# Transposing the quantised FFN intermediate with a DMA on the SP queue instead of TensorE, with the tile loop fully unrolled

A Trainium2 kernel in raw Bass, reviewed for correctness before it was run.

## The reference

~~~python
import numpy as np
import jax
import jax.numpy as jnp
def _softmax(x, axis=-1):
    return jax.nn.softmax(x, axis=axis)
def _gelu(x):
    return jax.nn.gelu(x, approximate=True)
def _silu(x):
    return jax.nn.silu(x)
def _sigmoid(x):
    return jax.nn.sigmoid(x)
def _layernorm(x, axis=-1, eps=1e-05):
    m = jnp.mean(x, axis=axis, keepdims=True)
    v = jnp.var(x, axis=axis, keepdims=True)
    return (x - m) / jnp.sqrt(v + eps)
def _scatter_add(tgt, idx, src, axis=0):
    return tgt.at[idx].add(src)
def _segment_sum(src, seg, n):
    return jax.ops.segment_sum(src, seg, n)
kernel_name = 'mk_adaln_ffn_d1_seqx_r8_feb0cd'
def setup_inputs(seed: int=0):
    np.random.seed(seed)
    _w = jnp.asarray
    def _rec_inputs():
        import jax
        import jax.numpy as jnp
        _rk = jax.random.key(seed)
        x = -0.0003929 + 0.9999 * jax.random.normal(jax.random.fold_in(_rk, 1), (64, 32, 512), jnp.float32)
        _lenS = 32 - jax.random.randint(jax.random.fold_in(_rk, 7), (64,), 0, max(1, 32 // 4) + 1, jnp.int32)
        _lenS2 = 32 - jax.random.randint(jax.random.fold_in(_rk, 8), (64,), 0, max(1, 32 // 4) + 1, jnp.int32)
        itok_B_8_3872 = jax.random.randint(jax.random.fold_in(_rk, 11), (64,), 8, 3873, jnp.int32)
        return (x, itok_B_8_3872)
    x, itok_B_8_3872 = _rec_inputs()
    def _L0_cond_setup():
        import math
        import jax, jax.numpy as jnp
        import numpy as np
        H, N, B, L = (32, 64, 16, 512)
        DT_MIN, DT_MAX = (0.001, 0.1)
        def _get_kernel(log_dt, C, log_A_real, A_imag, length):
            Cc = C[..., 0] + 1j * C[..., 1]
            dt = jnp.exp(log_dt)
            A = -jnp.exp(log_A_real) + 1j * A_imag
            dtA = A * dt[:, None]
            P = dtA[:, :, None] * jnp.arange(length, dtype=jnp.float32)
            Cs = Cc * (jnp.exp(dtA) - 1.0) / A
            K = 2.0 * jnp.einsum('hn,hnl->hl', Cs, jnp.exp(P)).real
            return K
        key = jax.random.key(seed)
        ks = jax.random.split(key, 6)
        u = jax.random.normal(ks[0], (B, H, L), dtype=jnp.float32)
        length = jax.random.randint(ks[1], (B,), 0, L)
        log_dt = jax.random.uniform(ks[2], (H,), dtype=jnp.float32) * (math.log(DT_MAX) - math.log(DT_MIN)) + math.log(DT_MIN)
        C = jax.random.normal(ks[3], (H, N, 2), dtype=jnp.float32)
        log_A_real = jnp.log(0.5 * jnp.ones((H, N), dtype=jnp.float32))
        A_imag = math.pi * jnp.broadcast_to(jnp.arange(N, dtype=jnp.float32), (H, N))
        D = jax.random.normal(ks[4], (H,), dtype=jnp.float32)
        return {'u': u, 'length': length, 'log_dt': log_dt, 'C': C, 'log_A_real': log_A_real, 'A_imag': A_imag, 'D': D}
    _L0_cond_all = _L0_cond_setup()
    _L0_cond_in = {k: v for k, v in _L0_cond_all.items() if k in ('log_dt', 'C', 'log_A_real', 'A_imag', 'D')}
    del _L0_cond_all
    def _L0_ffn_setup():
        import jax, jax.numpy as jnp
        import numpy as np
        import math
        SQRT7 = math.sqrt(7.0)
        EPS = 1e-05
        def int4_quant(x):
            beta = jnp.mean(jnp.abs(x), axis=-1, keepdims=True)
            x_q = jnp.clip(jnp.round(x * SQRT7 / (beta + EPS)), -8, 7)
            return x_q * (beta * SQRT7) / SQRT7
        def int8_quant(x):
            gamma = jnp.max(jnp.abs(x), axis=-1, keepdims=True)
            x_q = jnp.clip(jnp.round(x * 127.0 / (gamma + EPS)), -128, 127)
            return x_q * gamma / 127.0
        def bitlinear(x, w, scale):
            w_mean = jnp.mean(jnp.abs(w))
            w_q = jnp.clip(jnp.round(w / (w_mean + EPS)), -1.0, 1.0)
            w_eff = w_q * w_mean * scale
            return jnp.einsum('...i,oi->...o', x, w_eff)
        key = jax.random.key(seed)
        ks = jax.random.split(key, 4)
        H, I = (512, 1376)
        B, S = (2, 256)
        x = jax.random.normal(ks[0], (B, S, H), dtype=jnp.float32)
        w_gate = jax.random.uniform(ks[1], (I, H), jnp.float32, -1.0, 1.0) / np.sqrt(H)
        w_up = jax.random.uniform(ks[2], (I, H), jnp.float32, -1.0, 1.0) / np.sqrt(H)
        w_down = jax.random.uniform(ks[3], (H, I), jnp.float32, -1.0, 1.0) / np.sqrt(I)
        ones = jnp.ones((1,), jnp.float32)
        return {'x': x, 'w_gate': w_gate, 'w_up': w_up, 'w_down': w_down, 's_gate': ones, 's_up': ones, 's_down': ones}
    _L0_ffn_all = _L0_ffn_setup()
    _L0_ffn_in = {k: v for k, v in _L0_ffn_all.items() if k in ('w_gate', 'w_up', 'w_down', 's_gate', 's_up', 's_down')}
    del _L0_ffn_all
    return {'x': x, 'itok_B_8_3872': itok_B_8_3872, 'L0_cond_log_dt': _L0_cond_in['log_dt'], 'L0_cond_C': _L0_cond_in['C'], 'L0_cond_log_A_real': _L0_cond_in['log_A_real'], 'L0_cond_A_imag': _L0_cond_in['A_imag'], 'L0_cond_D': _L0_cond_in['D'], 'L0_ffn_w_gate': _L0_ffn_in['w_gate'], 'L0_ffn_w_up': _L0_ffn_in['w_up'], 'L0_ffn_w_down': _L0_ffn_in['w_down'], 'L0_ffn_s_gate': _L0_ffn_in['s_gate'], 'L0_ffn_s_up': _L0_ffn_in['s_up'], 'L0_ffn_s_down': _L0_ffn_in['s_down']}
def reference(x, itok_B_8_3872, L0_cond_log_dt, L0_cond_C, L0_cond_log_A_real, L0_cond_A_imag, L0_cond_D, L0_ffn_w_gate, L0_ffn_w_up, L0_ffn_w_down, L0_ffn_s_gate, L0_ffn_s_up, L0_ffn_s_down):
    import jax
    import jax.numpy as jnp
    def _L0_cond_ref(u, length, log_dt, C, log_A_real, A_imag, D):
        import math
        import jax, jax.numpy as jnp
        import numpy as np
        H, N, B, L = (32, 64, 16, 512)
        DT_MIN, DT_MAX = (0.001, 0.1)
        def _get_kernel(log_dt, C, log_A_real, A_imag, length):
            Cc = C[..., 0] + 1j * C[..., 1]
            dt = jnp.exp(log_dt)
            A = -jnp.exp(log_A_real) + 1j * A_imag
            dtA = A * dt[:, None]
            P = dtA[:, :, None] * jnp.arange(length, dtype=jnp.float32)
            Cs = Cc * (jnp.exp(dtA) - 1.0) / A
            K = 2.0 * jnp.einsum('hn,hnl->hl', Cs, jnp.exp(P)).real
            return K
        Bq, Hq, Lq = u.shape
        mask = (jnp.arange(Lq) < length[:, None]).astype(u.dtype)
        u_m = u * mask[:, None, :]
        kernel = _get_kernel(log_dt, C, log_A_real, A_imag, Lq)
        n = 2 * Lq
        k_f = jnp.fft.rfft(kernel, n=n)
        u_f = jnp.fft.rfft(u_m, n=n)
        y = jnp.fft.irfft(u_f * k_f, n=n)[..., :Lq]
        y = y + u_m * D[:, None]
        return y * mask[:, None, :]
    def _L0_ffn_ref(x, w_gate, w_up, w_down, s_gate, s_up, s_down):
        import jax, jax.numpy as jnp
        import numpy as np
        import math
        SQRT7 = math.sqrt(7.0)
        EPS = 1e-05
        def int4_quant(x):
            beta = jnp.mean(jnp.abs(x), axis=-1, keepdims=True)
            x_q = jnp.clip(jnp.round(x * SQRT7 / (beta + EPS)), -8, 7)
            return x_q * (beta * SQRT7) / SQRT7
        def int8_quant(x):
            gamma = jnp.max(jnp.abs(x), axis=-1, keepdims=True)
            x_q = jnp.clip(jnp.round(x * 127.0 / (gamma + EPS)), -128, 127)
            return x_q * gamma / 127.0
        def bitlinear(x, w, scale):
            w_mean = jnp.mean(jnp.abs(w))
            w_q = jnp.clip(jnp.round(w / (w_mean + EPS)), -1.0, 1.0)
            w_eff = w_q * w_mean * scale
            return jnp.einsum('...i,oi->...o', x, w_eff)
        xq = int4_quant(x)
        gate = bitlinear(xq, w_gate, s_gate)
        up = bitlinear(xq, w_up, s_up)
        gate = jnp.square(jax.nn.relu(gate))
        inter = int8_quant(up * gate)
        return bitlinear(inter, w_down, s_down)
    x = x + _L0_ffn_ref(_L0_cond_ref(x, itok_B_8_3872, L0_cond_log_dt, L0_cond_C, L0_cond_log_A_real, L0_cond_A_imag, L0_cond_D), L0_ffn_w_gate, L0_ffn_w_up, L0_ffn_w_down, L0_ffn_s_gate, L0_ffn_s_up, L0_ffn_s_down)
    return x
_drawn_inputs = setup_inputs
def setup_inputs(seed=0):
    import zlib
    import numpy as np
    out = dict(_drawn_inputs(seed))
    spreads = {'L0_cond_log_A_real': (-0.6931471824645996, 0.2)}
    factors = {}
    for name, (base, spread) in spreads.items():
        noise = np.random.default_rng([zlib.crc32(name.encode()), seed]).standard_normal(out[name].shape)
        drawn = base * np.exp(spread * noise) if base else spread * noise
        out[name] = jnp.asarray(drawn.astype(out[name].dtype))
    for name, factor in factors.items():
        out[name] = (out[name] * factor).astype(out[name].dtype)
    return out
~~~

## The kernel before

This version passed the check below.

Parts that the change does not touch are left out, as marked.

~~~python
from contextlib import ExitStack
import concourse.bass as bass
from concourse import mybir
P = 128
ALU = mybir.AluOpType
ACT = mybir.ActivationFunctionType
AX = mybir.AxisListType
BF16 = mybir.dt.bfloat16
F32 = mybir.dt.float32
I32 = mybir.dt.int32
I16 = mybir.dt.int16
ROUND = 1.5 * 2.0 ** 23
EPS = 1e-5
SQRT7 = 7.0 ** 0.5
LOG2E = 1.4426950408889634
LN2_HI, LN2_LO = 0.693145751953125, 1.42860677e-06
TWO_PI = (6.28125, 0.0019352436065673828, 6.3618434e-08)
HALF_PI = 1.5707963267948966
def adaln_ffn(nc, x, length, log_dt, C, log_A_real, A_imag, Dskip,
              w_gate, w_up, w_down, s_gate, s_up, s_down, out):
    B, H, L = x.shape
    N = log_A_real.shape[1]
    I = w_gate.shape[0]
    assert B * 2 == P and L == 4 * P and N * 2 == P and w_gate.shape[1] == L
    T = B * H // P
    KB = L // P
    IB = -(-I // P)
    IR = I - (IB - 1) * P
    HG = H // 2
    JB = 32
    JA = L // JB
    CH = [(0, 416), (416, 512), (928, I - 928)]
    NC = len(CH)
    IG = -(-IB // 2)
    SPLIT = 6
    IT_SPLIT = 6
    k_back = nc.dram_tensor("k_back", [H, L + P], F32, kind="Internal")
    with ExitStack() as ctx:
        def sb(name, shape, dt=F32):
            return ctx.enter_context(nc.sbuf_tensor(name, shape, dt))
        def psum(name):
            return ctx.enter_context(nc.psum_tensor(name, [P, 512], F32))
        def sem(name):
            return ctx.enter_context(nc.semaphore(name))
# ... lines 45 to 51 left out
        DOWN_ACT, DOWN_DVE = (0, 2, 4), (1, 3, 5)
        COPY_ACT, COPY_DVE = (5, 7, 9, 11), (0, 1, 2, 3, 4, 6, 8, 10)
# ... lines 54 to 91 left out
        w_int = [sb("int_gate", [P, IB, L], I16), sb("int_up", [P, IB, L], I16),
                 sb("int_down", [P, KB, I], I16)]
        w_bits = [t[:].bitcast(BF16) for t in w_int]
        gate_t = sb("gate_t", [P, KB, I], BF16)
        up_t = sb("up_t", [P, KB, I], BF16)
        down_t = sb("down_t", [P, IB, L], BF16)
        wsum = sb("wsum", [P, 3, 2])
        weps = sb("weps", [P, 3])
# ... lines 100 to 113 left out
        yinv = sb("yinv", [P, 1])
        yscale = sb("yscale", [P, 1])
        beta = [sb(f"beta{p}", [P, 1]) for p in range(2)]
        gu_scale = [sb(f"gu_scale{p}", [P, 2]) for p in range(2)]
        q_t = [sb(f"q_t{p}", [P, KB, P], BF16) for p in range(2)]
        g2 = [sb(f"g2_{p}", [P, 512]) for p in range(2)]
        inter = sb("inter", [P, I])
        imax = sb("imax", [P, NC])
        gamma = sb("gamma", [P, 1])
        gam127 = sb("gam127", [P, 1])
        iscale = sb("iscale", [P, 1])
        oscale = [sb(f"oscale{p}", [P, 1]) for p in range(2)]
        inter_q = sb("inter_q", [P, I], I16)
        i_t = sb("i_t", [P, IB, P], BF16)
        o_sb = [sb(f"o_sb{p}", [P, L]) for p in range(2)]
        y_low = y_r[:].bitcast(BF16)[:, ::2]
        pt = [inter[:, i * HG * JB // 2:(i + 1) * HG * JB // 2] for i in range(4)]
        steps_i = o_sb[0][:].bitcast(I32)
        par_loaded = sem("par_loaded")
        d_loaded = sem("d_loaded")
        dve_summed = sem("dve_summed")
        rest_loaded = sem("rest_loaded")
        w_loaded = [[sem(f"w_loaded{m}{i}") for i in range(2)] for m in range(3)]
        x_loaded = [sem(f"x_loaded{p}") for p in range(2)]
        res_loaded = [sem(f"res_loaded{p}") for p in range(2)]
# ... lines 139 to 166 left out
        xt_turned = sem("xt_turned")
        xt_copied = sem("xt_copied")
        conv_done = sem("conv_done")
        y_masked = sem("y_masked")
        y_summed = sem("y_summed")
        yscale_ready = sem("yscale_ready")
        y_rounded = sem("y_rounded")
        q_turned = sem("q_turned")
        q_copied = sem("q_copied")
        gu_done = sem("gu_done")
        relu_done = sem("relu_done")
        g2_ready = sem("g2_ready")
        inter_ready = sem("inter_ready")
        inter_quant = sem("inter_quant")
        last_quant = sem("last_quant")
        it_turned = sem("it_turned")
        it_act_copied = sem("it_act_copied")
        it_dve_copied = sem("it_dve_copied")
        down_done = sem("down_done")
        out_ready = sem("out_ready")
        def wait(eng, s, v):
            if not isinstance(v, int) or v > 0:
                eng.wait_ge(s, v)
        def weight_part(m, i):
            first, n = (SPLIT * P, I) if m == 2 else (SPLIT, IB)
            cut = slice(0, first) if i == 0 else slice(first, n)
            return (slice(None), slice(None), cut) if m == 2 else (slice(None), cut, slice(None))
        def in_dram(t, tile, half):
            return t[:, bass.ds(2 * tile + half, 1), :].rearrange("b h s -> b (h s)")
        def half_rows(half):
            return slice(half * B, (half + 1) * B)
        LOOP0, LOOP1 = 2, T - 2
        def iterations(eng, body, last=T):
            for m in range(LOOP0):
                body(m, m // 2, m % 2, m)
            with eng.Fori(LOOP0 // 2, LOOP1 // 2) as i:
                for p in range(2):
                    body(2 * i + p, i, p, None)
            for m in range(LOOP1, last + 1):
                body(m, m // 2, m % 2, m)
        def inner_blocks(k):
            m, g = k // IG, k % IG
            c0, c1 = 2 * g * P, min((2 * g + 2) * P, I)
            bank = wt_ps[k % 4][:].bitcast(I16).rearrange("p (k c) -> p k c", k=KB)
            return (gate_t, up_t)[m][:, :, c0:c1], bank[:, :, 0:c1 - c0]
        def down_blocks(g):
            c, bank = 2 * g, down_bank(g)[:].bitcast(I16)
            if c < IB - 1:
                return down_t[:, c:c + 2, :], bank.rearrange("p (c o) -> p c o", c=2)
            return down_t[0:IR, c, :], bank[0:IR, 0:L]
        PAR_LOADS, REST_LOADS = 5, 5
        K_EARLY = 4
        K_PARTS = [(0, 0, K_EARLY), (0, K_EARLY, HG), (1, 0, HG)]
        block = ctx.enter_context(nc.Block())
        @block.sync
        def _(sp):
# ... lines 223 to 226 left out
            ):
                sp.dma_start(dst, src).then_inc(par_loaded, 16)
            def load_x(tile, p):
                for half in range(2):
                    sp.dma_start(x_in[p][half_rows(half), :], in_dram(x, tile, half)).then_inc(x_loaded[p], 16)
            def load_inner(m, w):
                full = w[0:(IB - 1) * P, :].rearrange("(c p) k -> p c k", p=P)
                sp.dma_start(raw[m][:, 0:SPLIT, :], full[:, 0:SPLIT, :]).then_inc(w_loaded[m][0], 16)
                sp.dma_start(raw[m][:, SPLIT:IB - 1, :], full[:, SPLIT:, :]).then_inc(w_loaded[m][1], 16)
                sp.dma_start(raw[m][0:IR, IB - 1, :], w[(IB - 1) * P:I, :]).then_inc(w_loaded[m][1], 16)
            load_inner(0, w_gate)
            load_x(0, 0)
# ... lines 239 to 241 left out
            for i in range(2):
                s = weight_part(2, i)
                sp.dma_start(raw[2][s], down_rows[s]).then_inc(w_loaded[2][i], 16)
            sp.wait_ge(zeros_ready, 1)
            for g in range(2):
                heads = k_back.ap()[g * HG:(g + 1) * HG]
                sp.dma_start(heads[:, L:L + P], zeros[:]).then_inc(k_zeroed, 16)
            def load_toep(tile, p):
                src = bass.AP(k_back, (2 * tile) * (L + P), [[1, P], [L + P, 2], [1, L]])
                sp.dma_start(toep[p][:], src).then_inc(toep_loaded[p], 16)
            def store_k(i):
                g, h0, h1 = K_PARTS[i]
                sp.wait_ge(k_ready, i + 1)
                dst = k_back.ap()[g * HG + h0:g * HG + h1, 0:L].rearrange("h (a b) -> a h b", b=JB)
                sp.dma_start(dst, k_sb[32 * i:32 * i + JA, h0:h1, :]).then_inc(k_stored[i], 16)
            store_k(0)
            sp.wait_ge(k_zeroed, 32)
            sp.wait_ge(k_stored[0], 16)
            load_toep(0, 0)
            load_toep(1, 1)
            store_k(1)
            store_k(2)
            sp.wait_ge(k_stored[1], 16)
            sp.wait_ge(k_stored[2], 16)
            def body(m, j, p, k):
                n = m + 2
                if k is None or k < T - 2:
                    sp.wait_ge(xt_turned, n - 1)
                    load_x(n, p)
                    sp.wait_ge(conv_done, n - 1)
                    load_toep(n, p)
                if k is None or k >= 2:
                    sp.wait_ge(out_ready, m - 1)
                    for half in range(2):
                        sp.dma_start(in_dram(out, m - 2, half), o_sb[p][half_rows(half), :]).then_inc(stored[p], 16)
                if k is None or k < T:
                    for half in range(2):
                        sp.dma_start(x_res[p][half_rows(half), :], in_dram(x, m, half)).then_inc(res_loaded[p], 16)
            iterations(sp, body, T + 1)
            for p in range(2):
                sp.wait_ge(stored[p], 32 * (T // 2))
        @block.gpsimd
        def _(pool):
# ... lines 285 to 321 left out
        def _(pe):
# ... lines 323 to 328 left out
            def mean(m):
                if m < 2:
                    pe.wait_ge(w_summed, 2 * (m + 1))
                else:
                    pe.wait_ge(w_summed, 5)
                    pe.wait_ge(dve_summed, 1)
                wait(pe, winv_ready, m)
                for i in range(2):
                    mm = pe.matmul(down_ps[:, m:m + 1], averaging[:], wsum[:, m, i:i + 1],
                                   start=(i == 0), stop=(i == 1))
                mm.then_inc(w_mean_ps, 1)
            def xt(n, j, p):
                pe.wait_ge(x_loaded[p], 32 * (j + 1))
                wait(pe, xt_copied, n)
                wait(pe, it_act_copied, n - 2)
                for i in range(KB):
                    mm = pe.transpose(tr_act_ps[:, i * P:(i + 1) * P], x_in[p][:, i * P:(i + 1) * P], ident[:])
                mm.then_inc(xt_turned, 1)
            def conv(n, j, p):
                pe.wait_ge(xt_copied, n + 1)
                pe.wait_ge(toep_loaded[p], 16 * (j + 1))
                wait(pe, y_masked, n)
                for i in range(KB):
                    for half in range(2):
                        mm = pe.matmul(conv_ps[half * B:(half + 1) * B, 0:L - i * P],
                                       x_t[:, i, half * B:(half + 1) * B], toep[p][:, half, i * P:L],
                                       start=(i == 0), stop=(i == KB - 1))
                mm.then_inc(conv_done, 1)
            def qt(n):
                pe.wait_ge(y_rounded, n + 1)
                wait(pe, q_copied, n)
                wait(pe, it_dve_copied, n - 1)
                for i in range(KB):
                    mm = pe.transpose(tr_dve_ps[:, i * P // 2:(i + 1) * P // 2].bitcast(BF16),
                                      y_low[:, i * P:(i + 1) * P], ident_bf[:])
                mm.then_inc(q_turned, 1)
            def copied(k):
                if k in COPY_ACT:
                    pe.wait_ge(w_act_copied, COPY_ACT.index(k) + 1)
                else:
                    pe.wait_ge(w_dve_copied, COPY_DVE.index(k) + 1)
            def turn_inner(m, g0, groups):
                for g in groups:
                    k = g0 + g
                    pe.wait_ge(w_rounded[m][0 if 2 * g + 2 <= SPLIT else 1], 1)
                    if k >= 4:
                        copied(k - 4)
                    bank = wt_ps[k % 4][:].bitcast(BF16).rearrange("p (k c) -> p k c", k=KB)
                    for c in range(2 * g, min(2 * g + 2, IB)):
                        r = P if c < IB - 1 else IR
                        o = (c - 2 * g) * P
                        for i in range(KB):
# ... lines 381 to 383 left out
            def turn_down(g):
                pe.wait_ge(w_rounded[2][0 if 2 * g + 2 <= SPLIT else 1], 1)
                if g in DOWN_DVE:
                    pe.wait_ge(y_masked, 3)
                    wait(pe, down_dve_copied, DOWN_DVE.index(g))
                else:
                    wait(pe, down_act_copied, DOWN_ACT.index(g))
                bank = down_bank(g)[:].bitcast(BF16).rearrange("p (c o) -> p c o", c=2)
                for c in range(2 * g, min(2 * g + 2, IB)):
                    r = P if c < IB - 1 else IR
                    for i in range(KB):
                        mm = pe.transpose(bank[0:r, c - 2 * g, i * P:(i + 1) * P],
                                          w_bits[2][:, i, c * P:c * P + r], ident_bf[:])
                mm.then_inc(down_turned, 1)
            def keep_clock(n):
                for _ in range(n):
                    pe.matmul(conv_ps[:], ident_bf[:], steps[:, 0:L // 2].bitcast(BF16), start=True, stop=True)
# ... lines 401 to 420 left out
            mm.then_inc(k_summed, 1)
            keep_clock(4)
            turn_inner(0, 0, range(3, IG))
            turn_inner(1, IG, range(0, 3))
            keep_clock(3)
            conv(0, 0, 0)
            xt(1, 0, 1)
# ... lines 428 to 431 left out
            def products(m, p, c, k):
                c0, cn = CH[c]
                bank = (NC * p + c) % 2
                pe.wait_ge(q_copied, m + 1)
                if k == 0:
                    pe.wait_ge(w_dve_copied, len(COPY_DVE))
                    pe.wait_ge(w_act_copied, len(COPY_ACT) if c else COPY_ACT.index(IG + 1) + 1)
                wait(pe, relu_done, NC * m + c - 1)
                wait(pe, inter_ready, NC * m + c - 1)
                for i in range(KB):
                    pe.matmul(gate_ps[bank][:, 0:cn], q_t[p][:, i, :], gate_t[:, i, c0:c0 + cn],
                              start=(i == 0), stop=(i == KB - 1))
                    mm = pe.matmul(up_ps[bank][:, 0:cn], q_t[p][:, i, :], up_t[:, i, c0:c0 + cn],
                                   start=(i == 0), stop=(i == KB - 1))
                mm.then_inc(gu_done, 1)
            def turn_inter(m, k):
                if k == T:
                    pe.wait_ge(y_masked, T)
                    keep_clock(8)
                    pe.wait_ge(last_quant, 1)
                else:
                    pe.wait_ge(inter_quant, m)
                pe.wait_ge(xt_copied, m + 2 if k is None else min(k + 2, T))
                for c in range(IT_SPLIT):
                    mm = pe.transpose(tr_act_ps[:, c * P // 2:(c + 1) * P // 2].bitcast(BF16),
                                      inter_q[:, c * P:(c + 1) * P].bitcast(BF16), ident_bf[:])
                mm.then_inc(it_turned, 1)
                if k == T:
                    pe.wait_ge(inter_quant, m)
                pe.wait_ge(q_copied, m + 1 if k is None else min(k + 1, T))
                for c in range(IT_SPLIT, IB):
                    r = P if c < IB - 1 else IR
                    o = (c - IT_SPLIT) * P // 2
                    mm = pe.transpose(tr_dve_ps[0:r, o:o + P // 2].bitcast(BF16),
                                      inter_q[:, c * P:c * P + r].bitcast(BF16), ident_bf[:])
                mm.then_inc(it_turned, 1)
            def down(m, k):
                pe.wait_ge(it_act_copied, m)
                if k == 1:
                    pe.wait_ge(down_act_copied, len(DOWN_ACT))
                    pe.wait_ge(down_dve_copied, len(DOWN_DVE))
                wait(pe, out_ready, m - 1)
                for c in range(IB):
                    if c == IT_SPLIT:
                        pe.wait_ge(it_dve_copied, m)
                    r = P if c < IB - 1 else IR
                    mm = pe.matmul(down_ps[:], i_t[0:r, c, :], down_t[0:r, c, :],
                                   start=(c == 0), stop=(c == IB - 1))
                mm.then_inc(down_done, 1)
            def body(m, j, p, k):
                if k is None or k < T:
                    products(m, p, 0, k)
                if k is None or k >= 1:
                    turn_inter(m, k)
                if k == 1:
                    turn_down(0)
                if k is None or k < T:
                    products(m, p, 1, k)
                    if k == 0:
                        mean(2)
                    if k == 1:
                        turn_down(1)
                    products(m, p, 2, k)
                    if k == 1:
                        turn_down(2)
                if k is None or k < T - 2:
                    xt(m + 2, j + 1, p)
                if k == 1:
# ... lines 500 to 502 left out
                    turn_down(5)
                if k is None or k >= 1:
                    down(m, k)
                if k is None or (k < T - 1 and k != 1):
                    qt(m + 1)
                if k is None or k < T - 2:
                    conv(m + 2, j + 1, p)
            iterations(pe, body)
        @block.scalar
        def _(act):
            def weight_sum(m, i):
                act.wait_ge(w_loaded[m][i], 16 if m == 2 or i == 0 else 32)
                nc.scalar.activation(w_bits[m][weight_part(m, i)], raw[m][weight_part(m, i)], ACT.Abs,
                                     accum_out=wsum[:, m, i:i + 1]).then_inc(w_summed, 1)
            def weight_round(m, i):
                act.wait_ge(winv_ready, m + 1)
                cut = weight_part(m, i)
                nc.scalar.activation(w_int[m][cut], raw[m][cut], ACT.Copy,
                                     scale=winv[:, m:m + 1]).then_inc(w_rounded[m][i], 1)
            def weight_copy(k):
                act.wait_ge(w_turned, k + 1)
                dst, src = inner_blocks(k)
                nc.scalar.activation(dst, src, ACT.Sign).then_inc(w_act_copied, 1)
            def down_copy(g):
                act.wait_ge(down_turned, g + 1)
                dst, src = down_blocks(g)
                nc.scalar.activation(dst, src, ACT.Sign).then_inc(down_act_copied, 1)
            def xt_copy(n):
                act.wait_ge(xt_turned, n + 1)
                nc.scalar.copy(x_t[:].rearrange("p k t -> p (k t)"), tr_act_ps[:]).then_inc(xt_copied, 1)
            def y_sum(n, p):
                act.wait_ge(y_masked, n + 1)
                wait(act, q_turned, n)
                nc.scalar.activation(y_r[:], y[:], ACT.Abs, accum_out=ysum[p][:]).then_inc(y_summed, 1)
            def y_round(n):
                act.wait_ge(yscale_ready, n + 1)
                nc.scalar.activation(y_r[:], y[:], ACT.Identity, bias=round_col[:],
                                     scale=yscale[:]).then_inc(y_rounded, 1)
            for g in range(2):
                act.dma_start(ldt_in[:, g:g + 1],
                              log_dt[g * HG:(g + 1) * HG].rearrange("(h a) -> h a", a=1)).then_inc(par_loaded, 16)
            act.wait_ge(zeros_ready, 2)
            for i in range(3):
                g, h0, h1 = K_PARTS[i]
                last = 32 * i + JA - 1
                act.dma_start(d_tail[last:last + 1, h0:h1, JB - 1],
                              Dskip[g * HG + h0:g * HG + h1].rearrange("(a h) -> a h", a=1),
                              allow_slow_non_contiguous=True).then_inc(d_loaded, 16)
            act.wait_ge(dve_consts, 1)
            nc.scalar.activation(warm[:], round_col[:], ACT.Abs)
            weight_sum(0, 0)
# ... lines 554 to 567 left out
            def body(m, j, p, k):
                def relu_square(c):
                    cn = CH[c][1]
                    bank = (NC * p + c) % 2
                    act.wait_ge(gu_done, NC * m + c + 1)
                    wait(act, inter_ready, NC * m + c - 1)
                    nc.scalar.activation(g2[bank][:, 0:cn], gate_ps[bank][:, 0:cn], ACT.Relu,
                                         scale=gu_scale[p][:, 0:1]).then_inc(relu_done, 1)
                    act.wait_ge(relu_done, NC * m + c + 1)
                    nc.scalar.activation(g2[bank][:, 0:cn], g2[bank][:, 0:cn],
                                         ACT.Square).then_inc(g2_ready, 1)
                if k is None or k < T:
                    act.wait_ge(yscale_ready, m + 1)
                    relu_square(0)
                if k is None or k < T - 1:
                    y_sum(m + 1, 1 - p)
                if k == 1:
                    down_copy(0)
                if k is None or k >= 1:
                    act.wait_ge(it_turned, 2 * m - 1)
                    nc.scalar.copy(i_t[:, 0:IT_SPLIT, :].rearrange("p c t -> p (c t)"),
                                   tr_act_ps[:, 0:IT_SPLIT * P // 2].bitcast(I16)).then_inc(it_act_copied, 1)
                if k is None or k < T:
                    relu_square(1)
                if k is None or k < T - 1:
                    y_round(m + 1)
                if k is None or k < T:
                    relu_square(2)
                if k == 1:
                    down_copy(2)
                if k is None or k < T - 2:
                    xt_copy(m + 2)
                if k == 0:
                    weight_round(2, 0)
                if k == 1:
                    down_copy(4)
            iterations(act, body)
        @block.vector
        def _(dve):
            v = nc.vector
            count = [0]
            def mark(ins):
                ins.then_inc(dve_step, 1)
                count[0] += 1
                return count[0]
            def after(n):
                dve.wait_ge(dve_step, n)
            def step(ins):
                after(mark(ins))
            v.memset(f[:, :, :, 0], 0.0)
            v.memset(round_col[:], ROUND)
            for m in range(2):
                v.memset(raw[m][IR:P, IB - 1, :], 0.0)
            v.memset(averaging[:], 1.0 / (I * L)).then_inc(dve_consts, 1)
            v.memset(zeros[:], 0.0).then_inc(zeros_ready, 1)
            v.memset(d_tail[:], 0.0).then_inc(zeros_ready, 1)
            dve.wait_ge(pool_consts, 3)
            v.tensor_copy(steps[:], steps_i)
            v.tensor_copy(ident_bf[:], ident[:]).then_inc(ident_ready, 1)
            dve.wait_ge(par_loaded, 16 * PAR_LOADS)
            v.tensor_copy(par_in[:, 2], c_in[:, :, :, 0])
            v.tensor_copy(par_in[:, 3], c_in[:, :, :, 1])
            v.tensor_copy(par_in[:, 4], ldt_in[:].rearrange("h (g a) -> h g a", a=1).broadcast_to([HG, 2, N])
                          ).then_inc(par_packed, 1)
            dve.wait_ge(par_turned, 1)
            v.tensor_copy(par[:].rearrange("p i h -> p (i h)"), tr_act_ps[:, 0:5 * HG]).then_inc(par_copied, 1)
            dve.wait_ge(par_copied, 1)
            FACT = [1.0]
            for d in range(1, 8):
# ... lines 637 to 643 left out
            n = mark(v.scalar_tensor_tensor(out=r, in0=k, scalar=-LN2_LO, in1=r, op0=ALU.mult, op1=ALU.add))
            ni = mark(v.tensor_scalar(i, k, 128.0, 127.0, ALU.min, ALU.add))
            after(n)
            n = mark(v.tensor_scalar(q, r, 1.0 / FACT[7], None, ALU.mult))
# ... lines 648 to 741 left out
            v.scalar_tensor_tensor(out=f[:, 1, :, 1], in0=em[:], scalar=1.0, in1=tz[:, 1],
                                   op0=ALU.add, op1=ALU.mult).then_inc(cs_inputs, 1)
            dve.wait_ge(cs_inputs, 1)
            def double(k, n, heads):
                fr, fi = f[:, 0, 0:heads, 1:n + 1], f[:, 1, 0:heads, 1:n + 1]
# ... lines 747 to 757 left out
            def weight_mean(m, step):
                dve.wait_ge(w_mean_ps, m + 1)
                v.tensor_copy(wscale[:, m:m + 1], down_ps[:, m:m + 1])
                step(v.tensor_scalar(weps[:, m:m + 1], down_ps[:, m:m + 1], EPS, None, ALU.add))
                v.reciprocal(winv[:, m:m + 1], weps[:, m:m + 1]).then_inc(winv_ready, 1)
            k = 1
            while k < JB:
                double(k, k, 2 * HG if k < JA else HG)
                k *= 2
                if k == 8:
                    weight_mean(0, step)
            dve.wait_ge(cs_ready, 1)
            csr, csi = (cs[:, c].rearrange("p (h a) -> p h a", a=1).broadcast_to([P, HG, JA]) for c in range(2))
            ar, ai = f[:, 0, HG:2 * HG, 0:JA], f[:, 1, HG:2 * HG, 0:JA]
# ... lines 772 to 785 left out
            def weight_copy(k):
                dve.wait_ge(w_turned, k + 1)
                dst, src = inner_blocks(k)
                v.tensor_scalar(dst, src, -1.0, 1.0, ALU.max, ALU.min).then_inc(w_dve_copied, 1)
            def weight_round(m, i):
                cut = weight_part(m, i)
                v.tensor_scalar(w_int[m][cut], raw[m][cut], winv[:, m:m + 1], None,
                                ALU.mult).then_inc(w_rounded[m][i], 1)
            def down_copy(g):
                dve.wait_ge(down_turned, g + 1)
                dst, src = down_blocks(g)
                v.tensor_scalar(dst, src, -1.0, 1.0, ALU.max, ALU.min).then_inc(down_dve_copied, 1)
            def y_mask(n):
                dve.wait_ge(conv_done, n + 1)
                v.scalar_tensor_tensor(out=y[:], in0=steps[:], scalar=lens[:], in1=conv_ps[:, ::-1],
                                       op0=ALU.is_lt, op1=ALU.mult).then_inc(y_masked, 1)
            def y_scale(n, p, step):
                dve.wait_ge(y_summed, n + 1)
                v.tensor_scalar(beta[p][:], ysum[p][:], 1.0 / L, None, ALU.mult)
                step(v.tensor_scalar(ybe[:], ysum[p][:], 1.0 / L, EPS, ALU.mult, ALU.add))
# ... lines 806 to 808 left out
            def q_copy(n, p):
                dve.wait_ge(q_turned, n + 1)
                v.tensor_scalar(q_t[p][:].rearrange("p k t -> p (k t)"), tr_dve_ps[:, 0:L // 2].bitcast(I16),
                                -8.0, 7.0, ALU.max, ALU.min).then_inc(q_copied, 1)
            def k_copy(i):
                g, h0, h1 = K_PARTS[i]
                dve.wait_ge(k_summed, min(i, 1) + 1)
                rows_i = slice(32 * i, 32 * i + JA)
                bank = tr_dve_ps[rows_i, :].rearrange("a (h b) -> a h b", b=JB)
                v.tensor_tensor(k_sb[rows_i, h0:h1, :], bank[:, h0:h1, ::-1], d_tail[rows_i, h0:h1, :],
                                ALU.add).then_inc(k_ready, 1)
            weight_copy(0)
            dve.wait_ge(d_loaded, 48)
            k_copy(0)
            dve.wait_ge(winv_ready, 1)
            weight_round(0, 1)
            weight_mean(1, step)
            weight_copy(1)
            weight_copy(2)
            dve.wait_ge(rest_loaded, 16 * REST_LOADS)
            v.tensor_copy(lens[:], len_i[:])
            step(v.tensor_tensor(wscale[:, 0:2], wscale[:, 0:2], scl[:, 0:2], ALU.mult))
# ... lines 831 to 840 left out
            y_mask(1)
            dve.wait_ge(w_loaded[2][1], 16)
            v.tensor_reduce(wsum[:, 2, 1:2], raw[2][weight_part(2, 1)], AX.XY, ALU.add,
                            apply_absolute_value=True).then_inc(dve_summed, 1)
            STEPS = 6
            BEFORE = [count[0]]
            def body(m, j, p, k):
                done = [0]
                def step(ins):
                    ins.then_inc(dve_step, 1)
                    done[0] += 1
                    dve.wait_ge(dve_step, BEFORE[0] + done[0] if k is not None
                                else BEFORE[0] + STEPS * (m - LOOP0) + done[0])
                def gated(c):
                    c0, cn = CH[c]
                    bank = (NC * p + c) % 2
                    dve.wait_ge(g2_ready, NC * m + c + 1)
                    v.scalar_tensor_tensor(out=inter[:, c0:c0 + cn], in0=up_ps[bank][:, 0:cn],
                                           scalar=gu_scale[p][:, 1:2], in1=g2[bank][:, 0:cn],
                                           op0=ALU.mult, op1=ALU.mult).then_inc(inter_ready, 1)
                    dve.wait_ge(inter_ready, NC * m + c + 1)
                    return v.tensor_reduce(imax[:, c:c + 1], inter[:, c0:c0 + cn], AX.X, ALU.max,
                                           apply_absolute_value=True)
                if k is None or 1 <= k < T:
                    dve.wait_ge(inter_quant, m)
                if k is None or k < T:
                    gated(0)
                if k is None or k < T - 1:
                    y_scale(m + 1, 1 - p, step)
                if k == 0:
                    weight_mean(2, step)
                    dve.wait_ge(winv_ready, 3)
                    v.scalar_tensor_tensor(out=wscale_dn[:], in0=wscale[:, 2:3], scalar=1.0 / 127.0,
                                           in1=scl[:, 2:3], op0=ALU.mult, op1=ALU.mult)
                if k is None or k >= 1:
                    dve.wait_ge(it_turned, 2 * m)
                    nb = IB - 1 - IT_SPLIT
                    v.tensor_copy(i_t[:, IT_SPLIT:IB - 1, :].rearrange("p c t -> p (c t)"),
                                  tr_dve_ps[:, 0:nb * P // 2].bitcast(I16))
                    v.tensor_copy(i_t[0:IR, IB - 1, :], tr_dve_ps[0:IR, nb * P // 2:(nb + 1) * P // 2].bitcast(I16)
                                  ).then_inc(it_dve_copied, 1)
                if k is None or k < T:
                    gated(1)
                if k == 0:
                    weight_round(2, 1)
                if k == 1:
                    down_copy(1)
                if k == 1:
                    down_copy(3)
                if k is None or k < T:
                    step(gated(2))
                if k is None or k < T - 1:
                    q_copy(m + 1, 1 - p)
                if k is None or k < T:
                    step(v.tensor_reduce(gamma[:], imax[:], AX.X, ALU.max))
                    v.tensor_scalar(oscale[p][:], gamma[:], wscale_dn[:], None, ALU.mult)
                    step(v.tensor_scalar(gam127[:], gamma[:], EPS, 1.0 / 127.0, ALU.add, ALU.mult))
                    step(v.reciprocal(iscale[:], gam127[:]))
                    if k != T - 1:
                        v.tensor_scalar(inter_q[:], inter[:], iscale[:], None, ALU.mult).then_inc(inter_quant, 1)
                    else:
                        for cut, ready in ((slice(0, IT_SPLIT * P), last_quant), (slice(IT_SPLIT * P, I), inter_quant)):
                            v.tensor_scalar(inter_q[:, cut], inter[:, cut], iscale[:], None,
                                            ALU.mult).then_inc(ready, 1)
                if k == 1:
                    down_copy(5)
                if k is None or k >= 1:
                    dve.wait_ge(down_done, m)
                    before = (m - 1) // 2 if k is not None else (j - 1 + p)
                    dve.wait_ge(res_loaded[1 - p], 32 * (before + 1))
                    if k is None or before > 0:
                        dve.wait_ge(stored[1 - p], 32 * before)
                    v.scalar_tensor_tensor(out=o_sb[1 - p][:], in0=down_ps[:], scalar=oscale[1 - p][:],
                                           in1=x_res[1 - p][:], op0=ALU.mult, op1=ALU.add).then_inc(out_ready, 1)
                if k is None or k < T - 2:
                    y_mask(m + 2)
                if k is not None:
                    BEFORE[0] += done[0]
                else:
                    assert done[0] == STEPS, done
                    if p == 1:
                        BEFORE[0] += STEPS * (LOOP1 - LOOP0)
            iterations(dve, body)
_INS = ['x', 'itok_B_8_3872', 'L0_cond_log_dt', 'L0_cond_C', 'L0_cond_log_A_real', 'L0_cond_A_imag', 'L0_cond_D',
        'L0_ffn_w_gate', 'L0_ffn_w_up', 'L0_ffn_w_down', 'L0_ffn_s_gate', 'L0_ffn_s_up', 'L0_ffn_s_down']
_OUTS = [((64, 32, 512), 'float32')]
def kernel(**inputs):
    import numpy as _np
    import concourse.bacc as _bacc
    from concourse import mybir as _mybir
    from concourse.bass_utils import run_bass_kernel_spmd as _run
    nc = _bacc.Bacc("TRN2", target_bir_lowering=False, num_devices=1)
    arrays, args = {}, []
    for name in _INS:
        a = _np.ascontiguousarray(inputs[name])
        arrays[f"in_{name}_dram"] = a
        args.append(nc.dram_tensor(f"in_{name}_dram", a.shape, _mybir.dt.from_np(a.dtype), kind="ExternalInput").ap())
    for i, (shape, dtype) in enumerate(_OUTS):
        dt = _mybir.dt.from_np(_np.dtype(dtype))
        args.append(nc.dram_tensor(f"out_{i}_dram", shape, dt, kind="ExternalOutput").ap())
# ... lines 941 to 944 left out
~~~

## The change

For tiles 0 to T-2 the change moves the transpose of the int8-quantised intermediate off TensorE and its two PSUM banks. SP issues one crossbar DMA transpose from `inter_q`, padded to `IB * P` columns, into a new int16 buffer `it_int`, and VectorE converts that to bf16 in `i_t`. The last tile keeps the TensorE path, split between ScalarE and VectorE, so the tail stays short. The tile loop is written out statically, and a new semaphore `it_loaded` orders the transposes.

~~~diff
--- before.py
+++ after.py
@@ -122,9 +122,10 @@
         gamma = sb("gamma", [P, 1])
         gam127 = sb("gam127", [P, 1])
         iscale = sb("iscale", [P, 1])
         oscale = [sb(f"oscale{p}", [P, 1]) for p in range(2)]
-        inter_q = sb("inter_q", [P, I], I16)
+        inter_q = sb("inter_q", [P, IB * P], I16)
+        it_int = sb("it_int", [P, IB, P], I16)
         i_t = sb("i_t", [P, IB, P], BF16)
         o_sb = [sb(f"o_sb{p}", [P, L]) for p in range(2)]
         y_low = y_r[:].bitcast(BF16)[:, ::2]
         pt = [inter[:, i * HG * JB // 2:(i + 1) * HG * JB // 2] for i in range(4)]
@@ -181,8 +182,9 @@
         last_quant = sem("last_quant")
         it_turned = sem("it_turned")
         it_act_copied = sem("it_act_copied")
         it_dve_copied = sem("it_dve_copied")
+        it_loaded = sem("it_loaded")
         down_done = sem("down_done")
         out_ready = sem("out_ready")
         def wait(eng, s, v):
             if not isinstance(v, int) or v > 0:
@@ -196,14 +198,9 @@
         def half_rows(half):
             return slice(half * B, (half + 1) * B)
         LOOP0, LOOP1 = 2, T - 2
         def iterations(eng, body, last=T):
-            for m in range(LOOP0):
-                body(m, m // 2, m % 2, m)
-            with eng.Fori(LOOP0 // 2, LOOP1 // 2) as i:
-                for p in range(2):
-                    body(2 * i + p, i, p, None)
-            for m in range(LOOP1, last + 1):
+            for m in range(last + 1):
                 body(m, m // 2, m % 2, m)
         def inner_blocks(k):
             m, g = k // IG, k % IG
             c0, c1 = 2 * g * P, min((2 * g + 2) * P, I)
@@ -264,8 +261,12 @@
             sp.wait_ge(k_stored[1], 16)
             sp.wait_ge(k_stored[2], 16)
             def body(m, j, p, k):
                 n = m + 2
+                if 1 <= k < T:
+                    sp.wait_ge(inter_quant, m)
+                    wait(sp, it_dve_copied, m - 1)
+                    sp.dma_start_transpose(it_int[:].bitcast(BF16), inter_q[:].bitcast(BF16)).then_inc(it_loaded, 16)
                 if k is None or k < T - 2:
                     sp.wait_ge(xt_turned, n - 1)
                     load_x(n, p)
                     sp.wait_ge(conv_done, n - 1)
@@ -339,9 +340,8 @@
                 mm.then_inc(w_mean_ps, 1)
             def xt(n, j, p):
                 pe.wait_ge(x_loaded[p], 32 * (j + 1))
                 wait(pe, xt_copied, n)
-                wait(pe, it_act_copied, n - 2)
                 for i in range(KB):
                     mm = pe.transpose(tr_act_ps[:, i * P:(i + 1) * P], x_in[p][:, i * P:(i + 1) * P], ident[:])
                 mm.then_inc(xt_turned, 1)
             def conv(n, j, p):
@@ -356,9 +356,8 @@
                 mm.then_inc(conv_done, 1)
             def qt(n):
                 pe.wait_ge(y_rounded, n + 1)
                 wait(pe, q_copied, n)
-                wait(pe, it_dve_copied, n - 1)
                 for i in range(KB):
                     mm = pe.transpose(tr_dve_ps[:, i * P // 2:(i + 1) * P // 2].bitcast(BF16),
                                       y_low[:, i * P:(i + 1) * P], ident_bf[:])
                 mm.then_inc(q_turned, 1)
@@ -443,47 +442,46 @@
                               start=(i == 0), stop=(i == KB - 1))
                     mm = pe.matmul(up_ps[bank][:, 0:cn], q_t[p][:, i, :], up_t[:, i, c0:c0 + cn],
                                    start=(i == 0), stop=(i == KB - 1))
                 mm.then_inc(gu_done, 1)
-            def turn_inter(m, k):
-                if k == T:
-                    pe.wait_ge(y_masked, T)
-                    keep_clock(8)
-                    pe.wait_ge(last_quant, 1)
-                else:
-                    pe.wait_ge(inter_quant, m)
-                pe.wait_ge(xt_copied, m + 2 if k is None else min(k + 2, T))
+            def turn_last():
+                pe.wait_ge(y_masked, T)
+                keep_clock(8)
+                pe.wait_ge(last_quant, 1)
+                pe.wait_ge(xt_copied, T)
                 for c in range(IT_SPLIT):
                     mm = pe.transpose(tr_act_ps[:, c * P // 2:(c + 1) * P // 2].bitcast(BF16),
                                       inter_q[:, c * P:(c + 1) * P].bitcast(BF16), ident_bf[:])
                 mm.then_inc(it_turned, 1)
-                if k == T:
-                    pe.wait_ge(inter_quant, m)
-                pe.wait_ge(q_copied, m + 1 if k is None else min(k + 1, T))
+                pe.wait_ge(inter_quant, T)
+                pe.wait_ge(q_copied, T)
                 for c in range(IT_SPLIT, IB):
                     r = P if c < IB - 1 else IR
                     o = (c - IT_SPLIT) * P // 2
                     mm = pe.transpose(tr_dve_ps[0:r, o:o + P // 2].bitcast(BF16),
                                       inter_q[:, c * P:c * P + r].bitcast(BF16), ident_bf[:])
                 mm.then_inc(it_turned, 1)
             def down(m, k):
-                pe.wait_ge(it_act_copied, m)
+                if k == T:
+                    pe.wait_ge(it_act_copied, 1)
+                else:
+                    pe.wait_ge(it_dve_copied, m)
                 if k == 1:
                     pe.wait_ge(down_act_copied, len(DOWN_ACT))
                     pe.wait_ge(down_dve_copied, len(DOWN_DVE))
                 wait(pe, out_ready, m - 1)
                 for c in range(IB):
-                    if c == IT_SPLIT:
+                    if c == IT_SPLIT and k == T:
                         pe.wait_ge(it_dve_copied, m)
                     r = P if c < IB - 1 else IR
                     mm = pe.matmul(down_ps[:], i_t[0:r, c, :], down_t[0:r, c, :],
                                    start=(c == 0), stop=(c == IB - 1))
                 mm.then_inc(down_done, 1)
             def body(m, j, p, k):
                 if k is None or k < T:
                     products(m, p, 0, k)
-                if k is None or k >= 1:
-                    turn_inter(m, k)
+                if k == T:
+                    turn_last()
                 if k == 1:
                     turn_down(0)
                 if k is None or k < T:
                     products(m, p, 1, k)
@@ -582,10 +580,11 @@
                 if k is None or k < T - 1:
                     y_sum(m + 1, 1 - p)
                 if k == 1:
                     down_copy(0)
-                if k is None or k >= 1:
-                    act.wait_ge(it_turned, 2 * m - 1)
+                if k == T:
+                    act.wait_ge(it_turned, 1)
+                    act.wait_ge(down_done, T - 1)
                     nc.scalar.copy(i_t[:, 0:IT_SPLIT, :].rearrange("p c t -> p (c t)"),
                                    tr_act_ps[:, 0:IT_SPLIT * P // 2].bitcast(I16)).then_inc(it_act_copied, 1)
                 if k is None or k < T:
                     relu_square(1)
@@ -615,8 +614,9 @@
             def step(ins):
                 after(mark(ins))
             v.memset(f[:, :, :, 0], 0.0)
             v.memset(round_col[:], ROUND)
+            v.memset(inter_q[:, I:IB * P], 0)
             for m in range(2):
                 v.memset(raw[m][IR:P, IB - 1, :], 0.0)
             v.memset(averaging[:], 1.0 / (I * L)).then_inc(dve_consts, 1)
             v.memset(zeros[:], 0.0).then_inc(zeros_ready, 1)
@@ -871,10 +871,15 @@
                     weight_mean(2, step)
                     dve.wait_ge(winv_ready, 3)
                     v.scalar_tensor_tensor(out=wscale_dn[:], in0=wscale[:, 2:3], scalar=1.0 / 127.0,
                                            in1=scl[:, 2:3], op0=ALU.mult, op1=ALU.mult)
-                if k is None or k >= 1:
-                    dve.wait_ge(it_turned, 2 * m)
+                if 1 <= k < T:
+                    dve.wait_ge(it_loaded, 16 * m)
+                    wait(dve, down_done, m - 1)
+                    v.tensor_copy(i_t[:], it_int[:]).then_inc(it_dve_copied, 1)
+                if k == T:
+                    dve.wait_ge(it_turned, 2)
+                    dve.wait_ge(down_done, T - 1)
                     nb = IB - 1 - IT_SPLIT
                     v.tensor_copy(i_t[:, IT_SPLIT:IB - 1, :].rearrange("p c t -> p (c t)"),
                                   tr_dve_ps[:, 0:nb * P // 2].bitcast(I16))
                     v.tensor_copy(i_t[0:IR, IB - 1, :], tr_dve_ps[0:IR, nb * P // 2:(nb + 1) * P // 2].bitcast(I16)
@@ -896,10 +901,13 @@
                     v.tensor_scalar(oscale[p][:], gamma[:], wscale_dn[:], None, ALU.mult)
                     step(v.tensor_scalar(gam127[:], gamma[:], EPS, 1.0 / 127.0, ALU.add, ALU.mult))
                     step(v.reciprocal(iscale[:], gam127[:]))
                     if k != T - 1:
-                        v.tensor_scalar(inter_q[:], inter[:], iscale[:], None, ALU.mult).then_inc(inter_quant, 1)
+                        if k >= 1:
+                            dve.wait_ge(it_loaded, 16 * m)
+                        v.tensor_scalar(inter_q[:, 0:I], inter[:], iscale[:], None, ALU.mult).then_inc(inter_quant, 1)
                     else:
+                        dve.wait_ge(it_loaded, 16 * (T - 1))
                         for cut, ready in ((slice(0, IT_SPLIT * P), last_quant), (slice(IT_SPLIT * P, I), inter_quant)):
                             v.tensor_scalar(inter_q[:, cut], inter[:, cut], iscale[:], None,
                                             ALU.mult).then_inc(ready, 1)
                 if k == 1:
~~~

## The check

The check is the build for the chip, then a run in the instruction-level simulator with its race detector on. The run must end, and the outputs must be finite and agree with the reference within bounds. The ways it can end:

A. it passes
B. a data race: two accesses to the same memory (SBUF, PSUM or DRAM) that nothing orders, a PSUM bank conflict among them
C. a semaphore race: a wait that different increments can meet, or an increment or clear that is not ordered with a wait and can change what the wait sees
D. deadlock or hang: instructions wait on each other for ever, whether the build finds the cycle, the simulator stops, or the run times out
E. NaN or inf turns up in an output or on the way
F. wrong values: finite, but they differ from the reference by more than the check allows
G. a read of memory that was never written or still holds another tile's data, or an access out of bounds
H. the build refuses the kernel: no space, an operand or instruction that the hardware rules do not allow, or a check of the builder such as low-precision accumulation
I. the chip stops the program with an error

## The review, before the run

Constants: T=16, IB=11, IR=96, I=1376, IB*P=1408, NC=3, KB=4.

**The transpose instruction (least trusted).** `sp.dma_start_transpose(it_int[:].bitcast(BF16), inter_q[:].bitcast(BF16))` takes a 2-D `[128, 1408]` source and a 3-D `[128, 11, 128]` destination.
- `down` needs block order, `it_int[p, c, t] = inter_q[t, c*128 + p]`. A builder that wants equal ranks would refuse the call, and a `(p c)` order would give wrong values. No visible line settles this.
- The rest fits the Trainium skill's "DMA: Bandwidth & Descriptors" page: the queue is SP (hardware descriptors), the element is 2 bytes, 128 partitions is a multiple of 16, and the destination is SBUF. The 32-byte destination alignment depends on the allocator.
- Negative int16 values are NaN patterns when viewed as bf16. The old TensorE transposes carried the same patterns and passed. A DMA moves bits, so a finiteness check on DMA data is the only risk.

**`inter_q`.** DVE writes it and SP's DMA reads it.
- In SP body m, `sp.wait_ge(inter_quant, m)` is met by the quantisation in DVE body m-1.
- DVE body m overwrites only after `dve.wait_ge(it_loaded, 16 * m)`. Exactly m transposes have been issued by then, so that value means all have landed.
- Body 15 waits for 240, which is 15 transposes.
- Pad columns 1376..1407 are zeroed by `v.memset(inter_q[:, I:IB * P], 0)`, early in the DVE queue and before any `inter_quant` increment. This is the same in-order pattern that `round_col` and `dve_consts` already use.

**`it_int`.** The DMA for body m waits for `it_dve_copied >= m-1`, and DVE reads after `it_loaded >= 16*m`. Only one transpose is in flight, so 16-step counts cannot mix and no second transposing stream exists.

**`i_t`.**
- DVE writes after `wait(dve, down_done, m - 1)`, and PE reads after `pe.wait_ge(it_dve_copied, m)`.
- At k=T, ACT and DVE write disjoint blocks after `down_done` 15.
- PE then waits for `it_act_copied` 1 and `it_dve_copied` 16. DVE increments 15 times in bodies 1..15 and once at T, which gives 16.
- All 11 blocks are initialised, and values up to 127 in magnitude are exact in bf16.

**PSUM banks.**
- In the tile loop `tr_act_ps` now holds only `xt` until the tail, so dropping the `it_act_copied` wait is sound. `xt_copied` protects it.
- `tr_dve_ps` is likewise protected by `q_copied`.
- `turn_last` waits for `xt_copied` 16 and `q_copied` 16. Both counts reach 16.
- `inter_quant` reaches 15 in bodies 0..14 plus one for the second cut of body 15, so 16. `last_quant` reaches 1 and `it_turned` reaches 2.

**Orderings lost with the removed waits.**
- ACT no longer waits on `it_turned` per tile. `g2` is still held by `inter_ready`, `y_r` by `q_turned`, and `x_t` by PE order through `xt_turned`.
- DVE's rewrite of `q_t`, `gu_scale` and `y` is still covered by `g2_ready` and `q_turned`.

**Deadlock.**
- SP body m needs DVE body m-1 to finish quantising and, for the store, `out_ready >= m-1`. It also needs `xt_turned` and `conv_done` at m+1, which come from PE body m-2.
- PE `xt(m+2)` needs the load issued in SP body m, after that transpose. DVE body m needs the transpose before `gated(1)`. Neither feeds back into SP body m.
- Body 1 with the `turn_down` copies also resolves. `products(1,·,2)` needs `inter_ready` 4, which `gated(0)` supplies, so `turn_down(3)` can release `down_copy(3)`.

**Unrolling.** `k` is always an integer, so `1 <= k < T` is legal. `BEFORE[0] += done[0]` keeps the `dve_step` waits exact. VectorE's counts for `stored` and `res_loaded` use `(m - 1) // 2`, and the count for `toep_loaded` uses `m // 2`, as before.

**Space.** The additions are 2816 + 64 bytes per partition. The large buffers visible or inferable come to roughly 195–200 KB against about 208 KiB usable (the Trainium skill's "SBUF — State Buffer"). It probably fits, though some allocations are not shown.

Chances: A 62, B 5, C 2, D 4, E 6, F 6, G 2, H 12, I 1.

Forecast: A

## The result

The version produced NaN or inf.

~~~text
NonfiniteError: inter_q has 30424 nan elements, 16.881214488636363%
~~~

## The repair

A later version passed the same check. Against the failing version:

~~~diff
--- before.py
+++ after.py
@@ -259,19 +259,19 @@
             store_k(1)
             store_k(2)
             sp.wait_ge(k_stored[1], 16)
             sp.wait_ge(k_stored[2], 16)
             def body(m, j, p, k):
                 n = m + 2
                 if 1 <= k < T:
                     sp.wait_ge(inter_quant, m)
                     wait(sp, it_dve_copied, m - 1)
-                    sp.dma_start_transpose(it_int[:].bitcast(BF16), inter_q[:].bitcast(BF16)).then_inc(it_loaded, 16)
+                    sp.dma_start_transpose(it_int[:], inter_q[:]).then_inc(it_loaded, 16)
                 if k is None or k < T - 2:
                     sp.wait_ge(xt_turned, n - 1)
                     load_x(n, p)
                     sp.wait_ge(conv_done, n - 1)
                     load_toep(n, p)
                 if k is None or k >= 2:
                     sp.wait_ge(out_ready, m - 1)
                     for half in range(2):
                         sp.dma_start(in_dram(out, m - 2, half), o_sb[p][half_rows(half), :]).then_inc(stored[p], 16)
~~~

## Why

**The fault.** The new line is `sp.dma_start_transpose(it_int[:].bitcast(BF16), inter_q[:].bitcast(BF16)).then_inc(it_loaded, 16)`. It gives the DMA the int16 buffer `inter_q` under a floating-point type. The bits are integers, and many of them spell NaN in bf16.

**The bit patterns.** A bf16 is a sign bit, eight exponent bits and seven mantissa bits. It is NaN when the exponent bits are all ones and the mantissa is not zero.
- The int16 values -1 to -127 are 0xFFFF down to 0xFF81. Every one is a NaN.
- -128 would be 0xFF80, which is minus infinity. It should not occur, because `iscale` is about 127 divided by the row's largest magnitude.
- The values 0 to 127 are zero or tiny positive numbers, so they are finite.

So each strictly negative quantised value counts as one NaN.

**The count.** `inter_q` has shape `[P, IB * P]`, which is 128 × 1408 = 180224 elements. The quotient 30424 / 180224 is 16.8812 %, the printed percentage. The check therefore looked at the whole buffer, which is the operand of this DMA. The PE transposes read it in blocks of at most 128 columns.

The share is plausible. `inter` is `up` times a squared relu. About half the entries are zero from the relu, about half of the rest are negative, and some round to zero. The pad columns are also zero.

**Order of events.** DVE body 0 quantises tile 0 into `inter_q[:, 0:I]` and increments `inter_quant`. SP body 1 passes `sp.wait_ge(inter_quant, m)` and issues the first transpose. That is the first instruction in the code to read `inter_q` as bf16. The message names no trip, so the link to tile 0 rests on code order.

**What it is not.** The memory was written. The pad is 32 × 128 = 4096 elements, far fewer than 30424, and `v.memset(inter_q[:, I:IB * P], 0)` clears it. Nor did the arithmetic produce a NaN, since the repaired version leaves every computing line as it was and passes.

**Why the older transposes passed.** `pe.transpose` reads the same bits with `.bitcast(BF16)`, both in the earlier kernel and in `turn_last` of the repaired one. Both versions pass. So the finiteness check that fired here does not stop those TensorE transposes, but it does stop this DMA.

**The repair.** It changes one line to `sp.dma_start_transpose(it_int[:], inter_q[:])`. Both operands keep their declared int16 type, still two bytes wide, and an int16 value cannot be NaN. The passing run shows that the builder accepts int16 here and that the 2-D source and 3-D destination give the block order that `down` needs.

The same bits should move either way, so the repair corrects the declared type of the data and thereby ends the objection. It should not change any number the kernel computes. The waits, the unrolling, the pad memset, the declaration of `it_int` and the tail path are the same in the version that passes.

**Not settled.** The failing run stopped at the check. Whether the bf16 form would have produced the right values without the check is not run.

## On a chip

Probably only the checker objects: the Trainium skill's "DMA: Bandwidth & Descriptors" page describes the crossbar transpose as reordering 2-byte data on the write side, and allows a cast only on DMAs issued from GpSimd, so a transpose from SP should carry the bits through unchanged. The page says nothing about NaN patterns in a transpose, and its dtype row for 2-byte types names bf16 and fp16, not the repair's int16. No run on a chip is shown for either form.

## The review in hindsight

The review saw the mechanism but forecast A, with 6 for E. It wrote "Negative int16 values are NaN patterns when viewed as bf16. The old TensorE transposes carried the same patterns and passed. A DMA moves bits, so a finiteness check on DMA data is the only risk."

It named the risk that fired and set it low; the grounds it gave are the earlier pass of `pe.transpose` and that a DMA moves bits. The earlier pass proved something about TensorE transposes alone. That the hardware moves bits does not say what the checker inspects.

The code gave at most a weak sign. Other engines read such transposed bits through an integer view, as in `tr_act_ps[:, 0:IT_SPLIT * P // 2].bitcast(I16)` and `tr_dve_ps[:, 0:L // 2].bitcast(I16)`. Those engines convert the values, so they need the integer view whatever the checker does. Still, in the lines shown, the new DMA is the first reader outside TensorE to take integer bits as bf16.

The size of the risk could also be worked out. All values from -1 to -127 are NaN, and `inter` is negative in a large share of its entries, so a finiteness check on that whole operand, read as bf16, was bound to fire.

The place named as least trusted, the layout of the 2-D to 3-D transpose, was the right line but the wrong doubt: the repaired run passes with the same shapes. The closed orderings on `inter_q`, `it_int` and `i_t` stand, since the repair leaves them as they were and passes.

## What to carry to other kernels

When integer data moves to another engine or path, check the dtype under which each new instruction reads it. Small negative int16 values (-1 to -127) are all NaN as bf16, so a bf16 view of data that holds them fails wherever the simulator tests that view for finite values. That one kind of instruction tolerates such a view, as `pe.transpose` does here, proves nothing for a DMA. If the new path accepts the integer type, pass the buffer under that type, and check the hardware rules for the types that path supports.
